# A change to a kernel

A Trainium2 kernel in raw Bass. Each change is traced through the code before it is run; then its result is given, and at the end why.

## The kernel

This version passes the check below. Parts that the changes do not touch are left out, as marked.

~~~python
import concourse.bass as bass
from concourse import mybir
from contextlib import ExitStack
def adaln_moe_two_layers(
    nc: bass.Bass,
    x: bass.AP,
    subj: bass.AP,
    lang: bass.AP,
    c0_w: bass.AP,
    c0_b: bass.AP,
    f0_router: bass.AP,
    f0_gate_up: bass.AP,
    f0_down: bass.AP,
    f0_sh_gate: bass.AP,
    f0_sh_up: bass.AP,
    f0_sh_down: bass.AP,
    c1_w1: bass.AP,
    c1_b1: bass.AP,
    c1_w2: bass.AP,
    c1_b2: bass.AP,
    c1_gamma: bass.AP,
    c1_beta: bass.AP,
# ... lines 23 to 32 left out
):
# ... lines 34 to 37 left out
    ALU = mybir.AluOpType
    ACT = mybir.ActivationFunctionType
    AX = mybir.AxisListType
    ds = bass.ds
    P = 128
    T, H = x.shape
    B = subj.shape[1]
    S = T // B
    NSUB = c0_w.shape[0]
# ... lines 47 to 49 left out
    NLANG = c1_b2.shape[0]
    A = c1_w1.shape[1] // NLANG
    E1, _, F1 = f1_w1.shape
    C1 = F1 // P
    TOP_K = 2
    CAP = min(max(4, -(-TOP_K * 5 * T // (4 * E1))), T)
    SHARED_SCALE = 0.1
    LN_EPS = 1e-5
    BIG = 2.0 ** 120
    TINY = 1.1920929e-07
    NT = T // P
    G = 4
    NG = NT // G
    GB = G * P // S
    GP = G * P
    QB = P // S
    NBLK = NT + E0 - 1
    NBLKP = -(-NBLK // 4) * 4
    U = 2
    UP = U * P
    GPE = CAP // UP
    NQ = E1 * GPE
    ROW = H + 1
    FAR = 65536
    DROP = 16384
    HID = NLANG * A
    NCH = -(-HID // P)
    TAIL = HID - (NCH - 1) * P
    LASTK = TAIL + NLANG
    KROWS = [P] * (NCH - 1) + [LASTK]
    assert CAP % UP == 0 and TAIL % 32 == 0 and NG % 2 == 0 and E1 % 2 == 0 and GPE % 2 == 1
    rows0 = nc.dram_tensor("rows0", (NBLKP * P, ROW), fp32).ap()
    back0 = nc.dram_tensor("back0", (T, H), fp32).ap()
    rows1 = nc.dram_tensor("rows1", (E1 * CAP, ROW), fp32).ap()
    back1 = nc.dram_tensor("back1", (TOP_K * T, H), fp32).ap()
# ... lines 85 to 91 left out
    with ctx:
        def sb(name, shape, dt=fp32):
            return ctx.enter_context(nc.sbuf_tensor(name, shape, dt))
        def sem(name):
            return ctx.enter_context(nc.semaphore(name))
        acc = sb("acc", [P, NT, H])
        featT = sb("featT", [P, T])
        disp = sb("disp", [P, NT, ROW])
# ... lines 100 to 124 left out
        sil = sb("sil", [P, C0, GP])
        y0g = [w_dn[:, k * GP:(k + 1) * GP].rearrange("p (i h) -> p i h", h=H) for k in range(4)]
        nrm = [c0w[:, k * GP:(k + 1) * GP].rearrange("p (i h) -> p i h", h=H) for k in range(2)]
        w1r = [w_gu[:, k * F1:(k + 1) * F1] for k in range(2)]
        w2r = [w_gu[:, (2 + k) * F1:(3 + k) * F1].rearrange("p (c h) -> p c h", c=C1) for k in range(2)]
        NX = GPE
        GX = 4 * F1
        grp_x = [w_gu[:, GX + k * U * ROW:GX + (k + 1) * U * ROW].rearrange("p (u r) -> p u r", r=ROW)
                 for k in range(NX)]
        FX = GX + NX * U * ROW
# ... lines 135 to 167 left out
        RT = NT // 4
        assert RT % G == 0
        W = NT * E0
        assert W == NT * TOP_K * E1 and W == 512
        lg = sb("lg", [P, W])
        t1 = sb("t1", [P, W])
# ... lines 174 to 177 left out
        before = sb("before", [P, E1], bf16)
# ... lines 179 to 204 left out
        PS = [ctx.enter_context(nc.psum_tensor(f"PS{i}", [P, 512], fp32)) for i in range(8)]
# ... lines 206 to 242 left out
        pe_dn = sem("pe_dn")
        acc0 = sem("acc0")
        bx_ld = [sem(f"bx_ld{s}") for s in range(4)]
        by_st = [sem(f"by_st{s}") for s in range(4)]
# ... lines 247 to 255 left out
        e_ix = sem("e_ix")
        y0_ld = [sem(f"y0_ld{k}") for k in range(4)]
        x1_done = sem("x1_done")
        b_xt = sem("b_xt")
        b_xc = sem("b_xc")
        b_xl = sem("b_xl")
        b_ws = sem("b_ws")
        b_w1 = sem("b_w1")
        b_rl = sem("b_rl")
        b_w2 = sem("b_w2")
        b_var = sem("b_var")
        b_std = sem("b_std")
        b_nb = sem("b_nb")
        b_nm = sem("b_nm")
        b_nt = sem("b_nt")
        b_xn = sem("b_xn")
        b_lg = sem("b_lg")
        b_lc = sem("b_lc")
        b_rk = sem("b_rk")
        b_bt = sem("b_bt")
        b_tk = sem("b_tk")
        ex_in = sem("ex_in")
        ex_out = sem("ex_out")
        mk1 = sem("mk1")
        pe_rank1 = sem("pe_rank1")
        slots1 = sem("slots1")
        codes0 = sem("codes0")
        codes1 = sem("codes1")
        sc1 = [[sem(f"sc1_{k}{h}") for h in range(2)] for k in range(2)]
        s_gu = sem("s_gu")
        s_sl = sem("s_sl")
        s_dn = sem("s_dn")
        s_ac = sem("s_ac")
        gx_ld = [sem(f"gx_ld{k}") for k in range(NX)]
        gy_st = [sem(f"gy_st{k}") for k in range(2)]
        w_ld = [sem(f"w_ld{k}") for k in range(2)]
        wb_ld = [sem(f"wb_ld{k}") for k in range(2)]
        q_xt = sem("q_xt")
        q_xc = sem("q_xc")
        q_xl = sem("q_xl")
        w_sp = sem("w_sp")
        q_gu = sem("q_gu")
        q_sl = sem("q_sl")
        q_dn = sem("q_dn")
        q_oc = sem("q_oc")
        q_ix = sem("q_ix")
        fy_ld = [sem(f"fy_ld{g}") for g in range(NG)]
        f_sc = sem("f_sc")
        f_ac = sem("f_ac")
        o_st = sem("o_st")
        pool_turn = sem("pool_turn")
        block = ctx.enter_context(nc.Block())
        mm = nc.tensor.matmul
        def at(ap, i):
            return ap[i] if isinstance(i, int) else ap[ds(i, 1)].squeeze(0)
        def tile(buf, i):
            return buf[:, i * P:(i + 1) * P]
        @block.sync
        def _(sp):
            sp.dma_start(acc[:, 0:G, :], x_g[0]).then_inc(x_ld[0], 16)
            sp.dma_start(w0off[:, :], subj).then_inc(ld_small, 16)
            sp.dma_start(subjI[:, :], subj.partition_broadcast(NSUB)).then_inc(ld_tab, 16)
            sp.dma_start(langI[:, :], lang.partition_broadcast(NLANG)).then_inc(ld_tab, 16)
            for dst, src in ((c0bs[:, :], c0_b), (gam[:, :], c1_gamma), (bet[:, :], c1_beta),
                             (rt0[:, :], f0_router), (rt1[:, :], f1_router)):
                sp.dma_start(dst, src).then_inc(ld_tab, 16)
            for g in range(1, NG):
                sp.dma_start(acc[:, g * G:(g + 1) * G, :], x_g[g]).then_inc(x_ld[g], 16)
            sp.dma_start(shg[:, :], f0_sh_gate).then_inc(ld_sh0, 16)
            sp.dma_start(shu[:, :], f0_sh_up).then_inc(ld_sh0, 16)
            sp.dma_start(shd[:, :, :], f0_sh_down.rearrange("(c p) h -> p c h", p=P)).then_inc(ld_sh0, 16)
            sp.wait_ge(poolk, 3)
            zw = ROW * 4
            for r in range(0, NBLKP * P, P * 4):
                sp.dma_start(rows0[r:r + P * 4, :].rearrange("(p a) r -> p (a r)", p=P),
                             zrow[:, 0:zw]).then_inc(zero0, 16)
            sp.dma_start(w_gu[:, :].rearrange("p (e f) -> p e f", e=E0),
                         f0_gate_up.rearrange("e p f -> p e f")).then_inc(ld_gu, 16)
            sp.dma_start(w_dn[:, :].rearrange("p (e c h) -> p e c h", e=E0, c=C0),
                         f0_down.rearrange("e (c p) h -> p e c h", p=P)).then_inc(ld_dn, 16)
            for r in range(0, E1 * CAP, P * 4):
                sp.dma_start(rows1[r:r + P * 4, :].rearrange("(p a) r -> p (a r)", p=P),
                             zrow[:, 0:zw]).then_inc(zero1, 16)
            for r in range(0, TOP_K * T, P * 8):
                sp.dma_start(back1[r:r + P * 8, :].rearrange("(p a) h -> p (a h)", p=P),
                             zrow[:, 0:8 * H]).then_inc(zero1, 16)
            sp.wait_ge(dve_ready, 1)
            sp.dma_start(a_w1[:, 0:HID], c1_w1).then_inc(ld_l1, 16)
            for c in range(NCH - 1):
                sp.dma_start(a_w2[:, c, :], c1_w2[c * P:(c + 1) * P, :]).then_inc(ld_l1, 16)
                sp.dma_start(a_b1[:, c:c + 1], c1_b1[c * P:(c + 1) * P, :]).then_inc(ld_l1, 16)
            c = NCH - 1
            sp.dma_start(a_w2[0:TAIL, c, :], c1_w2[c * P:HID, :]).then_inc(ld_l1, 16)
            sp.dma_start(a_w2[TAIL:LASTK, c, :], c1_b2).then_inc(ld_l1, 16)
            sp.dma_start(a_b1[0:TAIL, c:c + 1], c1_b1[c * P:HID, :]).then_inc(ld_l1, 16)
            sp.dma_start(sw1[:, :], f1_sh_w1).then_inc(ld_l1, 16)
            sp.dma_start(sw2[:, :, :], f1_sh_w2.rearrange("(c p) h -> p c h", p=P)).then_inc(ld_l1, 16)
            sp.dma_start(sb1[:, :], f1_sh_b1).then_inc(ld_l1, 16)
            sp.dma_start(sb2[:, :], f1_sh_b2.partition_broadcast(P)).then_inc(ld_l1, 16)
            def load_block(j, s, first=False):
                if not first:
                    sp.wait_ge(e_xt, j - 3)
                    sp.wait_ge(e_ix, j - 3)
                sp.dma_start(blk_x[s][:, :], at(rows0_b, j)).then_inc(bx_ld[s], 16)
            sp.wait_ge(sc0, 16 * NT)
            for j in range(4):
# ... lines 362 to 367 left out
            for g in range(NG):
                if g >= 4:
                    sp.wait_ge(x1_done, g - 3)
                sp.dma_start(y0g[g % 4], back0_g[g]).then_inc(y0_ld[g % 4], 16)
            def load_weights(e, k, split=None):
                if split is not None:
                    sp.wait_ge(w_sp, split)
                sp.dma_start(w1r[k], at(f1_w1, e)).then_inc(w_ld[k], 16)
            def load_rest(e, k, free_at=None):
                if free_at is not None:
                    sp.wait_ge(q_oc, free_at)
                sp.dma_start(w2r[k], at(f1_w2, e).rearrange("(c p) h -> p c h", p=P)).then_inc(wb_ld[k], 16)
                sp.dma_start(b1r[k][:, :], at(f1_b1, e)).then_inc(wb_ld[k], 16)
                sp.dma_start(b2r[k][:, :], f1_b2[ds(e, 1), :].partition_broadcast(P)).then_inc(wb_ld[k], 16)
            def load_group(m, k, first=False):
                if not first:
                    sp.wait_ge(q_xt, m - (NX - 1))
                    sp.wait_ge(q_ix, m - (NX - 1))
                sp.dma_start(grp_x[k], at(rows1_q, m)).then_inc(gx_ld[k], 16)
# ... lines 387 to 411 left out
            for g in range(NG):
                sp.wait_ge(f_ac, g + 1)
                sp.dma_start(out_g[g], acc[:, g * G:(g + 1) * G, :]).then_inc(o_st, 16)
            sp.wait_ge(o_st, 16 * NG)
        @block.gpsimd
        def _(pool):
            gp = nc.gpsimd
            gp.memset(ident[:, :], 0.0).then_inc(poolk, 1)
            pool.wait_ge(poolk, 1)
            gp.affine_select(out=ident[:, :], in_=ident[:, :], compare_op=ALU.not_equal, fill=1.0,
                             base=0, pattern=[[-1, P]], channel_multiplier=1).then_inc(poolk, 1)
            gp.memset(zrow[:, :], 0.0).then_inc(poolk, 1)
            gp.memset(tri[:, :], -1.0).then_inc(poolk, 1)
            gp.memset(ones_b[:, :], 1.0).then_inc(poolk, 1)
            gp.memset(rst[:, :], 1.0).then_inc(poolk, 1)
            gp.memset(rst1[:, :], 1.0).then_inc(poolk, 1)
            pool.wait_ge(poolk, 7)
            gp.affine_select(out=tri[:, :], in_=tri[:, :], compare_op=ALU.is_ge, fill=0.0,
                             base=0, pattern=[[-1, P]], channel_multiplier=1).then_inc(poolk, 1)
            gp.memset(rst[:, :].rearrange("p (e i) -> p e i", i=NT)[:, :, 0:1], 0.0).then_inc(poolk, 1)
            gp.memset(rst1[:, :].rearrange("p (e i) -> p e i", i=RT)[:, :, 0:1], 0.0).then_inc(poolk, 1)
            gp.iota(rowI[:, :], pattern=[[1, 1]], base=0, channel_multiplier=1).then_inc(poolk, 1)
            gp.iota(codes[:, :], pattern=[[-P, NT]], base=FAR, channel_multiplier=-1,
                    allow_small_or_imprecise_dtypes=True).then_inc(poolk, 1)
            gp.iota(revE[:, :], pattern=[[-1, E0]], base=E0, channel_multiplier=0,
                    allow_small_or_imprecise_dtypes=True).then_inc(poolk, 1)
            gp.iota(baseE[:, :], pattern=[[CAP, E1]], base=-DROP, channel_multiplier=0,
                    allow_small_or_imprecise_dtypes=True).then_inc(poolk, 1)
            gp.iota(jrow[:, :], pattern=[[P, NBLKP]], base=0, channel_multiplier=0,
                    allow_small_or_imprecise_dtypes=True).then_inc(poolk, 1)
            gp.iota(colL[:, 0:HID], pattern=[[1, NLANG], [0, A]], base=0, channel_multiplier=0,
                    allow_small_or_imprecise_dtypes=True).then_inc(poolk, 1)
            gp.iota(colL[:, HID:NCH * P], pattern=[[1, NCH * P - HID]], base=0, channel_multiplier=0,
                    allow_small_or_imprecise_dtypes=True).then_inc(poolk, 1)
            gp.memset(ones_f[:, :], 1.0).then_inc(poolk, 1)
            gp.memset(epsc[:, :], LN_EPS).then_inc(poolk, 1)
            pool.wait_ge(poolk, 19)
            gp.tensor_copy(disp[:, :, H:ROW], codes[:, :].unsqueeze(2)).then_inc(codes0, 1)
            pool.wait_ge(zero0, 16 * (NBLKP // 4))
            pool.wait_ge(slots0, 1)
            pool.wait_ge(codes0, 1)
            for t in range(NT):
                if t % G == 0:
                    pool.wait_ge(scaled, t + G)
                gp.indirect_dma_start(rows0, bass.IndirectOffsetOnAxis(ap=slot[:, 0, t:t + 1], axis=0),
                                      disp[:, t, :], None, bounds_check=NBLKP * P - 1,
                                      oob_is_err=False).then_inc(sc0, 16)
            last_token = pool.to_reg(T - 1)
            with pool.Fori(0, NBLKP // 8) as it:
                for c in range(8):
                    s = c % 4
                    pool.wait_ge(e_oc, it * 8 + (c + 1))
                    pool.sem_inc(pool_turn)
                    gp.indirect_dma_start(back0, bass.IndirectOffsetOnAxis(ap=blk_i[c][:, 0:1], axis=0),
                                          blk_y[s][:, :], None, bounds_check=last_token,
                                          oob_is_err=False).then_inc(by_st[s], 16)
            pool.wait_ge(zero1, 16 * (E1 * CAP // (4 * P) + TOP_K * T // (8 * P)))
            HT = NT // 2
            for k in range(TOP_K):
                for t in range(NT):
                    if k == 0 and t % RT == 0:
                        pool.wait_ge(slots1, t // RT + 1)
                        pool.wait_ge(b_tk, (t + RT) // G)
                    if k == 1 and t == 0:
                        pool.wait_ge(slots1, NT // RT + 1)
                    gp.indirect_dma_start(rows1, bass.IndirectOffsetOnAxis(ap=slot[:, k, t:t + 1], axis=0),
                                          disp[:, t, :], None, bounds_check=E1 * CAP - 1,
                                          oob_is_err=False).then_inc(sc1[k][t // HT], 16)
                    if (k, t) in ((0, NT - 8), (1, HT - 8)):
                        h = k
                        pool.wait_ge(sc1[0][h], 16 * HT)
                        half = slice(h * HT, (h + 1) * HT)
                        gp.tensor_scalar(disp[:, half, H:ROW], codes[:, half].unsqueeze(2), float(-T), None,
                                         ALU.add).then_inc(codes1, 1)
                        pool.wait_ge(codes1, h + 1)
            last_row = pool.to_reg(TOP_K * T - 1)
            with pool.Fori(0, E1 // 2) as it:
                for v in range(2 * GPE):
                    k = v % 2
                    pool.wait_ge(q_oc, it * (2 * GPE) + (v + 1))
                    pool.sem_inc(pool_turn)
                    for u in range(U):
                        gp.indirect_dma_start(back1, bass.IndirectOffsetOnAxis(ap=grp_i[v % NX][:, u:u + 1], axis=0),
                                              grp_y[k][:, u, :], None, bounds_check=last_row,
                                              oob_is_err=False).then_inc(gy_st[k], 16)
        @block.scalar
        def _(eng):
            sc = nc.scalar
            def cp(dst, src):
                return sc.activation(dst, src, ACT.Copy)
            eng.dma_start(c0w[:, :].rearrange("p (s h) -> p s h", s=NSUB),
                          c0_w.rearrange("s p h -> p s h")).then_inc(ld_c0w, 16)
            eng.preload_act_table(ACT.Sigmoid)
            def copy_x(n):
                eng.wait_ge(pe_xt, n + 1)
                cp(xT[n % 2][:, :], PS[0][:, :]).then_inc(xT_done, 1)
            copy_x(0)
            for n in range(NG + 1):
                if n < NG:
                    if n + 1 < NG:
                        copy_x(n + 1)
                    for b in range(2):
                        eng.wait_ge(pe_c, QB * n + b + 1)
                        cp(condS[b * S:(b + 1) * S, :, :],
                           PS[1 + b][0:S, :].rearrange("p (i h) -> p i h", h=H)).then_inc(condA, 1)
                if n >= 1:
                    eng.wait_ge(pe_tok, n)
# ... lines 519 to 535 left out
            def copy_xT(j, k):
                eng.wait_ge(e_xt, j + 1)
                cp(blk_xT[k][:, :], PS[5 + k][:, 0:P]).then_inc(e_xc, 1)
            def silu(j, k):
                eng.wait_ge(e_gu, j + 1)
                sc.activation(blk_s[k][:, :], PS[k][:, 0:F0], ACT.Silu).then_inc(e_sl, 1)
            def copy_aT(j, k):
                eng.wait_ge(e_ta, j + 1)
                cp(blk_aT[k][:, :], PS[2 + k][:, 0:F0]).then_inc(e_at, 1)
            def act_stage(j, k, first=False, last=False):
                if not last:
                    copy_xT(j + 1, 1 - k)
                silu(j, k)
                if not first:
                    copy_aT(j - 1, 1 - k)
# ... lines 551 to 560 left out
            def copy_x1(n):
                eng.wait_ge(b_xt, n + 1)
                cp(xh[n % 2][:, :], PS[0][:, :]).then_inc(b_xc, 1)
            def copy_rows(m):
                eng.wait_ge(b_bt, m + 1)
                cp(disp[:, m * G:(m + 1) * G, 0:H],
                   PS[6][:, :].rearrange("p (i h) -> p i h", h=H)).then_inc(b_tk, 1)
            def shared1_silu(n):
                for c in range(C1):
                    eng.wait_ge(s_gu, C1 * n + c + 1)
                    eng.wait_ge(b_w2, NG)
                    if n >= 2:
                        eng.wait_ge(s_dn, n - 1)
                    sc.activation(act[n % 2][:, c, :], PS[c][:, :], ACT.Silu,
                                  bias=sb1[:, c:c + 1]).then_inc(s_sl, 1)
# ... lines 576 to 605 left out
            def q_copy(q, q_slot):
                eng.wait_ge(q_xt, q + 1)
                cp(xh[q_slot][:, 0:UP], PS[0][:, 0:UP]).then_inc(q_xc, 1)
            def q_silu(q, k, e, biases=None):
                if biases is not None:
                    eng.wait_ge(wb_ld[e], biases)
                for c in range(C1):
                    if c % 2 == 0:
                        eng.wait_ge(q_gu, q * (C1 // 2) + (c // 2 + 1))
                    sc.activation(act[k][:, c, 0:UP], PS[1 + k * (C1 // 2) + c // 2][:, (c % 2) * UP:(c % 2 + 1) * UP],
                                  ACT.Silu, bias=b1r[e][:, c:c + 1]).then_inc(q_sl, 1)
            def q_stage(q, b, it48=0, last=False):
                if not last:
                    q_copy(q + 1, (b + 1) % 2)
                q_silu(q, b % 2, b // GPE % 2,
                       it48 + (b // (2 * GPE) + 1) * 48 if b % GPE == 0 else None)
# ... lines 622 to 635 left out
        def _(dve):
            v = nc.vector
            chain = [0]
            def link(ins):
                chain[0] += 1
                ins.then_inc(dch, 1)
                dve.wait_ge(dch, chain[0])
            def bc(ap, shape):
                return ap.to_broadcast(shape)
# ... lines 645 to 662 left out
            def first_max(vals, ne, keys, out, i0, n):
                shape = [P, n, ne]
                w3 = lambda a: a[:, i0 * ne:(i0 + n) * ne].rearrange("p (i e) -> p i e", e=ne)
                top, best = m1[:, i0:i0 + n], m3[:, i0:i0 + n]
                link(v.tensor_reduce(top, w3(vals), AX.X, ALU.max))
                link(v.tensor_tensor(w3(keys), w3(vals), bc(top.unsqueeze(2), shape), ALU.is_equal))
                link(v.tensor_tensor(w3(keys), w3(keys), bc(revE[:, E0 - ne:E0].unsqueeze(1), shape), ALU.mult))
                link(v.tensor_reduce(best, w3(keys), AX.X, ALU.max))
                link(v.tensor_tensor(out, w3(keys), bc(best.unsqueeze(2), shape), ALU.is_equal))
# ... lines 672 to 674 left out
            for n in range(NG + 1):
                if n >= 1:
                    m = n - 1
                    dve.wait_ge(pe_ht, n)
                    v.tensor_tensor(featT[:, m * GP:n * GP].rearrange("p (b s) -> p b s", s=S),
                                    PS[5][:, :].rearrange("p (b s) -> p b s", s=S),
                                    bc(c0bT[:, m * GB:n * GB].unsqueeze(2), [P, GB, S]),
                                    ALU.add).then_inc(hT_done, 1)
                if n < NG:
                    for b in range(2, 4):
# ... lines 685 to 693 left out
            def glu0(n):
                for c in range(C0):
                    dve.wait_ge(sil_done, C0 * n + c + 1)
                    dve.wait_ge(pe_gu, 2 * C0 * n + 2 * c + 2)
                    if n >= 2:
                        dve.wait_ge(pe_dn, n - 1)
                    v.tensor_tensor(act[n % 2][:, c, :], PS[2 * c + 1][:, :], sil[:, c, :],
                                    ALU.mult).then_inc(act_done, 1)
            def add0(n):
                dve.wait_ge(pe_dn, n + 1)
                a = acc[:, n * G:(n + 1) * G, :]
                v.tensor_tensor(a, a, PS[4][:, :].rearrange("p (i h) -> p i h", h=H), ALU.add).then_inc(acc0, 1)
            v.engine_nop().then_inc(mx0, 1)
            link(v.tensor_tensor_scan(seen[:, :], rst[:, :], mask[:, :], 0.0, ALU.mult, ALU.add))
            v.engine_nop().then_inc(mk0, 1)
            glu0(0)
            dve.wait_ge(pe_rank0, 1)
            link(v.tensor_scalar(padI[:, :], PS[6][:, 0:E0], float(P - 1), None, ALU.add))
            link(v.tensor_scalar(padI[:, :], padI[:, :], P.bit_length() - 1, P.bit_length() - 1,
                                 ALU.arith_shift_right, ALU.arith_shift_left))
            link(v.tensor_copy(padF[:, :], padI[:, :]))
            link(v.tensor_tensor_scan(endE[:, :], ones_f[:, :], padF[:, :], 0.0, ALU.mult, ALU.add))
            link(v.tensor_tensor(padF[:, :], endE[:, :], padF[:, :], ALU.subtract))
            link(v.tensor_tensor(et(t3[:, :], NT), et(PS[5][:, :], NT),
                                 bc(padF[:, :].unsqueeze(2), [P, E0, NT]), ALU.add))
            link(v.tensor_tensor(t3[:, :], t3[:, :], mask[:, :], ALU.mult))
            link(v.tensor_reduce(slotF[:, 0, :], by_t(t3[:, :], NT), AX.X, ALU.add))
            v.tensor_copy(slot[:, 0, :], slotF[:, 0, :]).then_inc(slots0, 1)
            link(v.tensor_tensor(cmpj[:, :, :], bc(jrow[:, :].unsqueeze(2), [1, NBLKP, E0 - 1]),
                                 bc(endE[0:1, 0:E0 - 1].unsqueeze(1), [1, NBLKP, E0 - 1]), ALU.is_ge))
            link(v.tensor_reduce(bexp[:, :], cmpj[:, :, :], AX.X, ALU.add))
            v.tensor_scalar(w_at[:, 0:NBLKP, 0], bexp[:, :], float(F0x2), None, ALU.mult)
            v.tensor_scalar(w_at[:, 2:NBLKP + 2, 1], bexp[:, :], float(C0 * H), None, ALU.mult).then_inc(blocks0, 1)
            for n in range(1, NG + 1):
                if n < NG:
                    glu0(n)
                add0(n - 1)
            def index(c, turn):
                dve.wait_ge(bx_ld[c % 4], turn * 32 + (c // 4 + 1) * 16)
                v.tensor_scalar(blk_i[c][:, :], blk_x[c % 4][:, H:ROW], -1.0, float(FAR), ALU.mult,
                                ALU.add).then_inc(e_ix, 1)
            def glu(j, k):
                dve.wait_ge(e_sl, j + 1)
                v.tensor_tensor(blk_a[k][:, :], PS[k][:, F0:F0x2], blk_s[k][:, :], ALU.mult).then_inc(e_ac, 1)
            def result(j, s, stored=None):
                dve.wait_ge(e_dn, j + 1)
                if stored is not None:
                    dve.wait_ge(by_st[s], stored)
                v.tensor_copy(blk_y[s][:, :], PS[4 if s % 2 == 0 else 7][:, 0:H]).then_inc(e_oc, 1)
            def dve_stage(j, c, turn=0, stored=None):
                index(c, turn)
                glu(j, c % 2)
                if not (isinstance(j, int) and j < 2):
                    result(j - 2, (c - 2) % 4, stored)
            for j in range(8):
                dve_stage(j, j, stored=16 if j >= 6 else None)
            with dve.Fori(0, NBLKP // 8 - 1) as it:
                for c in range(8):
                    dve_stage(it * 8 + (8 + c), c, it + 1, it * 32 + 16 * ((c + 2) // 4 + 1))
            for j in range(NBLKP - 2, NBLKP):
                result(j, j % 4, 16 * (j // 4))
            dve.wait_ge(acc0, NG)
            def residual(n):
                dve.wait_ge(y0_ld[n % 4], 16 * (n // 4 + 1))
                a = acc[:, n * G:(n + 1) * G, :]
                v.tensor_tensor(a, a, y0g[n % 4], ALU.add).then_inc(x1_done, 1)
            WE = NT * E1
            L3 = [P, NT, E1]
            def choice_slots(k, i0, n, pos):
                cols = slice(k * WE + i0 * E1, k * WE + (i0 + n) * E1)
                link(v.scalar_tensor_tensor(out=keep[:, cols], in0=pos, scalar=float(CAP), in1=mask[:, cols],
                                            op0=ALU.is_lt, op1=ALU.mult))
                link(v.tensor_tensor(et(t3[:, cols], n), et(pos, n), bc(baseE[:, :].unsqueeze(2), [P, E1, n]),
                                     ALU.add))
                if k == 0:
                    v.engine_nop().then_inc(b_rk, 1)
                link(v.tensor_tensor(t3[:, cols], t3[:, cols], keep[:, cols], ALU.mult))
                link(v.tensor_reduce(slotF[:, k, i0:i0 + n], by_t(t3[:, cols], n), AX.X, ALU.add))
                v.tensor_scalar(slot[:, k, i0:i0 + n], slotF[:, k, i0:i0 + n], float(DROP), None,
                                ALU.add).then_inc(slots1, 1)
            def first_choices(r):
                cols = slice(r * RT * E1, (r + 1) * RT * E1)
                first_max(lg, E1, t2, by_t(mask[:, cols], RT), r * RT, RT)
                link(v.tensor_tensor_scan(seen[:, cols], rst1[:, :], mask[:, cols], 0.0, ALU.mult, ALU.add))
                v.engine_nop().then_inc(mk1, 1)
            def first_slots(r):
                dve.wait_ge(pe_rank1, r + 1)
                last = et(seen[:, r * RT * E1:(r + 1) * RT * E1], RT)[:, :, RT - 1]
                if r == 0:
                    link(v.tensor_copy(before[:, :], last))
                else:
                    link(v.tensor_tensor(before[:, :], before[:, :], last, ALU.add))
                choice_slots(0, r * RT, RT, PS[7][:, WE:WE + RT * E1])
            def x1_low(n):
                dve.wait_ge(b_xc, n + 1)
                if n >= 2:
                    dve.wait_ge(b_w1, NCH * (n - 1))
                v.tensor_tensor(xl[n % 2][:, :], PS[0][:, :], xh[n % 2][:, :].bitcast(fp32),
                                ALU.subtract).then_inc(b_xl, 1)
            dve.wait_ge(ld_l1, 16 * (2 * (NCH - 1) + 8))
            link(v.tensor_copy(a_w1h[:, :], a_w1[:, :]))
            v.tensor_tensor(a_w1l[:, :], a_w1[:, :], a_w1h[:, :].bitcast(fp32), ALU.subtract).then_inc(b_ws, 1)
            residual(0)
            x1_low(0)
            residual(1)
            for n in range(NG + 3):
                if n + 1 < NG:
                    x1_low(n + 1)
                if n + 2 < NG:
                    residual(n + 2)
                if 1 <= n < NG + 1:
                    m = n - 1
                    k = m % 2
                    dve.wait_ge(b_w2, n)
                    dve.wait_ge(x1_done, n)
                    if m >= 2:
                        dve.wait_ge(b_nt, m - 1)
                    link(v.tensor_tensor(nrm[k][:, :, :], PS[4][:, :].rearrange("p (i h) -> p i h", h=H),
                                         acc[:, m * G:(m + 1) * G, :], ALU.add))
                    for i in range(G):
                        ins = v.bn_stats(bn6[:, i, :], nrm[k][:, i, :])
                    link(ins)
                    for i in range(G):
                        ins = v.bn_aggr(mv[:, i, :], bn6[:, i, :])
                    ins.then_inc(b_var, 1)
                if 2 <= n < NG + 2:
                    g = n - 2
                    dve.wait_ge(b_nt, g + 1)
                    f3 = featT[:, g * GP:(g + 1) * GP].rearrange("p (b s) -> p b s", s=S)
                    link(v.tensor_tensor(f3, PS[5][:, :].rearrange("p (b s) -> p b s", s=S),
                                         bc(gamT[:, g * GB:(g + 1) * GB].unsqueeze(2), [P, GB, S]), ALU.mult))
                    v.tensor_tensor(f3, f3, bc(betT[:, g * GB:(g + 1) * GB].unsqueeze(2), [P, GB, S]),
                                    ALU.add).then_inc(b_xn, 1)
                if (n - 3) * G % RT == 0 and n > 3:
                    first_slots((n - 3) * G // RT - 1)
                if 1 <= n < NG + 1:
                    dve.wait_ge(b_std, n)
                    link(v.reciprocal(rstd[k][:, :], rstd[k][:, :]))
                    v.scalar_tensor_tensor(out=nmr[k][:, :], in0=mv[:, :, 0], scalar=-1.0, in1=rstd[k][:, :],
                                           op0=ALU.mult, op1=ALU.mult).then_inc(b_nb, 1)
                if n >= 3:
                    m = n - 3
                    dve.wait_ge(b_lg, m + 1)
                    v.tensor_copy(lg[:, m * G * E1:(m + 1) * G * E1], PS[7][:, 0:G * E1]).then_inc(b_lc, 1)
                    if (m + 1) * G % RT == 0:
                        dve.wait_ge(b_lc, m + 1)
                        first_choices((m + 1) * G // RT - 1)
            def add1(n):
                dve.wait_ge(s_dn, n + 1)
                a = acc[:, n * G:(n + 1) * G, :]
                link(v.scalar_tensor_tensor(out=a, in0=PS[4][:, :].rearrange("p (i h) -> p i h", h=H),
                                            scalar=SHARED_SCALE, in1=a, op0=ALU.mult, op1=ALU.add))
                v.tensor_tensor(a, a, bc(sb2[:, :].unsqueeze(1), [P, G, H]), ALU.add).then_inc(s_ac, 1)
            link(v.tensor_reduce(m1[:, :], te(lg[:, 0:WE], E1), AX.X, ALU.max))
            v.tensor_tensor(te(t1[:, 0:WE], E1), te(lg[:, 0:WE], E1), bc(m1[:, :].unsqueeze(2), L3),
                            ALU.subtract).then_inc(ex_in, 1)
            first_slots(NT // RT - 1)
            dve.wait_ge(ex_out, 1)
            link(v.tensor_reduce(m1[:, :], te(t1[:, 0:WE], E1), AX.X, ALU.add))
            link(v.reciprocal(m1[:, :], m1[:, :]))
            link(v.tensor_tensor(te(lg[:, 0:WE], E1), te(t1[:, 0:WE], E1), bc(m1[:, :].unsqueeze(2), L3), ALU.mult))
            parts = lambda a: a.rearrange("p (r e i) -> p r i e", e=E1, i=RT)
            rie = lambda a: a.rearrange("p (r i e) -> p r i e", e=E1, i=RT)
            link(v.tensor_scalar(rie(t2[:, 0:WE]), parts(mask[:, 0:WE]), -1.0, 1.0, ALU.mult, ALU.add))
            link(v.tensor_tensor(t2[:, 0:WE], lg[:, 0:WE], t2[:, 0:WE], ALU.mult))
            first_max(t2, E1, t1, by_t(mask[:, WE:2 * WE], NT), 0, NT)
            link(v.tensor_tensor_scan(seen[:, WE:2 * WE], rst[:, 0:WE], mask[:, WE:2 * WE], 0.0, ALU.mult, ALU.add))
            v.engine_nop().then_inc(mk1, 1)
            link(v.tensor_scalar(sb2[:, :], sb2[:, :], SHARED_SCALE, None, ALU.mult))
            add1(0)
            dve.wait_ge(pe_rank1, NT // RT + 1)
            link(v.tensor_scalar(cnt1[:, :], PS[6][:, 0:E1], float(CAP), None, ALU.min))
            link(v.tensor_tensor(et(t1[:, 0:WE], NT), et(PS[5][:, 0:WE], NT), bc(cnt1[:, :].unsqueeze(2), [P, E1, NT]),
                                 ALU.add))
            choice_slots(1, 0, NT, t1[:, 0:WE])
            add1(1)
            add1(2)
            link(v.tensor_tensor(rie(t2[:, 0:WE]), parts(keep[:, 0:WE]), rie(lg[:, 0:WE]), ALU.mult))
            link(v.tensor_tensor(te(t2[:, WE:2 * WE], E1), by_t(keep[:, WE:2 * WE], NT), te(lg[:, 0:WE], E1), ALU.mult))
            link(v.tensor_reduce(wk[:, :, :], t2[:, :].rearrange("p (k i e) -> p k i e", k=TOP_K, e=E1), AX.X, ALU.add))
            link(v.tensor_tensor(m1[:, :], wk[:, 0, :], wk[:, 1, :], ALU.add))
            link(v.tensor_scalar(m1[:, :], m1[:, :], TINY, None, ALU.max))
            link(v.reciprocal(m1[:, :], m1[:, :]))
            link(v.tensor_tensor(wk[:, :, :], wk[:, :, :], bc(m1[:, :].unsqueeze(1), [P, TOP_K, NT]), ALU.mult))
            for n in range(3, NG):
                add1(n)
            def q_index(k, turn):
                dve.wait_ge(gx_ld[k], turn * 16 + 16)
                v.tensor_scalar(grp_i[k][:, :], grp_x[k][:, :, H], -1.0, float(FAR), ALU.mult,
                                ALU.add).then_inc(q_ix, 1)
            def q_low(q, k):
                dve.wait_ge(q_xc, q + 1)
                v.tensor_tensor(xl[k][:, 0:UP], PS[0][:, 0:UP], xh[k][:, 0:UP].bitcast(fp32),
                                ALU.subtract).then_inc(q_xl, 1)
            def split_weights(k, loaded, e2):
                dve.wait_ge(w_ld[k], loaded)
                v.tensor_copy(w1h[k][:, :], w1r[k]).then_inc(w_sp, 1)
                dve.wait_ge(w_sp, e2 + 1)
                v.tensor_tensor(w1l[k][:, :], w1r[k], w1h[k][:, :].bitcast(fp32), ALU.subtract).then_inc(w_sp, 1)
            def q_result(q, k, e, turn=None):
                dve.wait_ge(q_dn, q + 1)
                if turn is not None:
                    dve.wait_ge(gy_st[k], turn * (16 * U))
                v.tensor_tensor(grp_y[k][:, :, :], PS[5 + k][:, 0:UP].rearrange("p (u h) -> p u h", h=H),
                                bc(b2r[e][:, :].unsqueeze(1), [P, U, H]), ALU.add).then_inc(q_oc, 1)
            def q_stage(q, b, it2=0, itg=0, it4=0, it16=0):
                if not (isinstance(q, int) and q + 2 >= NQ):
                    q_index((b + 2) % NX, it2 + (b + 2) // NX)
                    q_low(q + 2, b % 2)
                q_result(q, b % 2, b // GPE % 2, itg + b // 2 if b >= 2 else None)
                if b % (2 * GPE) == 1:
                    split_weights(1, it16 + 16 * (b // (2 * GPE) + 1), it4 + (b // (2 * GPE) * 4 + 2))
                if b % (2 * GPE) == GPE + 1 and not (isinstance(q, int) and q + GPE >= NQ):
                    split_weights(0, it16 + 16 * (b // (2 * GPE) + 2), it4 + (b // (2 * GPE) * 4 + 4))
            split_weights(0, 16, 0)
# ... lines 909 to 919 left out
            for g in range(NG):
                dve.wait_ge(fy_ld[g], 16 * TOP_K)
                for i in range(G):
                    t = g * G + i
                    ins = v.scalar_tensor_tensor(out=acc[:, t, :], in0=back[0][g][:, i, :], scalar=wk[:, 0, t:t + 1],
                                                 in1=acc[:, t, :], op0=ALU.mult, op1=ALU.add)
                link(ins)
                dve.wait_ge(f_sc, g + 1)
                a = acc[:, g * G:(g + 1) * G, :]
                v.tensor_tensor(a, a, back[1][g], ALU.add).then_inc(f_ac, 1)
        @block.tensor
        def _(pe):
            def tr(dst, src, k=P):
                return nc.tensor.transpose(dst, src, ident[0:k, 0:k])
            def x_in(n):
                pe.wait_ge(x_ld[n], 16)
                if n >= 1:
                    pe.wait_ge(xT_done, n)
                for i in range(G):
                    last = tr(tile(PS[0], i), acc[:, n * G + i, :])
                last.then_inc(pe_xt, 1)
            pe.wait_ge(poolk, 2)
# ... lines 942 to 988 left out
            def shared0_up(n):
                for c in range(C0):
                    for w, b in ((shg, 2 * c), (shu, 2 * c + 1)):
                        if n >= 1:
                            pe.wait_ge(act_done, C0 * (n - 1) + c + 1)
                        mm(PS[b][:, :], w[:, c * P:(c + 1) * P], featT[:, n * GP:(n + 1) * GP],
                           start=True, stop=True).then_inc(pe_gu, 1)
            def shared0_down(n):
                pe.wait_ge(act_done, C0 * (n + 1))
                if n >= 1:
                    pe.wait_ge(acc0, n)
                for i in range(G):
                    for c in range(C0):
                        last = mm(tile(PS[4], i), tile(act[n % 2][:, c, :], i), shd[:, c, :],
                                  start=c == 0, stop=c == C0 - 1)
                last.then_inc(pe_dn, 1)
# ... lines 1005 to 1015 left out
            def x_tr(j, s, turn, k):
                pe.wait_ge(bx_ld[s], turn * 16 + 16)
                tr(PS[5 + k][:, 0:P], blk_x[s][:, 0:H]).then_inc(e_xt, 1)
            def gate_up(j, k, off):
                pe.wait_ge(e_xc, j + 1)
                mm(PS[k][:, :], blk_xT[k][:, :], w_gu[:, ds(off, F0x2)], start=True, stop=True).then_inc(e_gu, 1)
            def a_tr(j, k):
                pe.wait_ge(e_ac, j + 1)
                for c in range(C0):
                    last = tr(tile(PS[2 + k], c), tile(blk_a[k], c))
                last.then_inc(e_ta, 1)
            def down(j, k, off, first=False):
                pe.wait_ge(e_at, j + 1)
                if not first:
                    pe.wait_ge(e_oc, j - 1)
                for c in range(C0):
                    last = mm(PS[4 if k == 0 else 7][:, 0:H], blk_aT[k][:, c * P:(c + 1) * P],
                              w_dn[:, ds(off + c * H, H)], start=c == 0, stop=c == C0 - 1)
                last.then_inc(e_dn, 1)
            def offsets(j, n):
                _, vals = nc.values_load_multi_w_load_instructions(
                    w_at[0:1, ds(j, n), :].rearrange("o j k -> o (j k)"), engines=(mybir.EngineType.PE,), min_val=0,
                    max_val=(E0 - 1) * max(F0x2, C0 * H),
                    skip_runtime_bounds_check_because="a count of at most E0 - 1, times the stride")
                return vals[0::2], [nc.s_assert_within(
                    v, 0, (E0 - 1) * C0 * H, skip_runtime_bounds_check_because="the down weights' stride")
                    for v in vals[1::2]]
            pe.wait_ge(acc0, NG)
            pe.wait_ge(blocks0, 1)
            pe.wait_ge(slots0, 1)
# ... lines 1046 to 1048 left out
            def pe_stages(j0, turn, offs_g, offs_d):
                for i in range(len(offs_g)):
                    j = j0 + i
                    static = isinstance(j, int)
                    if not (static and j == NBLKP - 1):
                        x_tr(j + 1, (i + 1) % 4, turn + (i + 1) // 4, (i + 1) % 2)
                    gate_up(j, i % 2, offs_g[i])
                    if not (static and j < 2):
                        down(j - 2, i % 2, offs_d[i], first=static and j < 4)
                    if not (static and j < 1):
                        a_tr(j - 1, (i + 1) % 2)
            x_tr(0, 0, 0, 0)
# ... lines 1061 to 1070 left out
            def x1_in(n):
                pe.wait_ge(x1_done, n + 1)
                if n >= 1:
                    pe.wait_ge(b_xl, n)
                for i in range(G):
                    last = tr(tile(PS[0], i), acc[:, n * G + i, :])
                last.then_inc(b_xt, 1)
            WE = NT * E1
            def rank1(r):
                cols = slice(r * RT * E1, (r + 1) * RT * E1)
                pos = PS[7][:, WE:WE + RT * E1]
                pe.wait_ge(mk1, r + 1)
                pe.wait_ge(b_lc, (r + 1) * RT // G)
                mm(pos, tri[:, :], mask[:, cols], start=True, stop=False)
                last = mm(pos, ones_b[:, :], seen[:, cols], start=False, stop=r == 0)
                if r:
                    last = mm(pos.rearrange("p (e i) -> p e i", i=RT), ones_b[:, :],
                              before[:, :].unsqueeze(2).to_broadcast([P, E1, RT]), start=False, stop=True)
                last.then_inc(pe_rank1, 1)
            def shared1_up(n):
                for c in range(C1):
                    if n >= 1:
                        pe.wait_ge(s_sl, C1 * (n - 1) + c + 1)
                    mm(PS[c][:, :], sw1[:, c * P:(c + 1) * P], featT[:, n * GP:(n + 1) * GP],
                       start=True, stop=True).then_inc(s_gu, 1)
            pe.wait_ge(b_ws, 1)
            x1_in(0)
            for n in range(NG + 3):
                if n == NG + 1:
                    pe.wait_ge(b_xl, NG)
                    pe.wait_ge(b_rl, NCH * NG)
                    pe.wait_ge(b_var, NG)
                    shared1_up(0)
                if n + 1 < NG:
                    x1_in(n + 1)
                if n < NG:
                    pe.wait_ge(b_xl, n + 1)
                    if n >= 1:
                        pe.wait_ge(b_rl, NCH * n)
                    for c in range(NCH):
                        cols = slice(c * P, (c + 1) * P)
                        mm(PS[1 + c][:, :], a_w1h[:, cols], xh[n % 2][:, :], start=True, stop=False)
                        mm(PS[1 + c][:, :], a_w1h[:, cols], xl[n % 2][:, :], start=False, stop=False)
                        mm(PS[1 + c][:, :], a_w1l[:, cols], xh[n % 2][:, :], start=False, stop=False)
                        mm(PS[1 + c][:, :].rearrange("p (b s) -> p b s", s=S), other[:, cols],
                           hot1b[:, n * GB:(n + 1) * GB].unsqueeze(2).to_broadcast([NLANG, GB, S]),
                           start=False, stop=True).then_inc(b_w1, 1)
                if 1 <= n < NG + 1:
                    m = n - 1
                    pe.wait_ge(b_rl, NCH * n)
                    if m >= 1:
                        pe.wait_ge(b_var, m)
                    for i in range(G):
                        for c in range(NCH):
                            last = mm(tile(PS[4], i), tile(act[m % 2][0:KROWS[c], c, :], i),
                                      a_w2[0:KROWS[c], c, :], start=c == 0, stop=c == NCH - 1)
                    last.then_inc(b_w2, 1)
                if (n - 3) * G % RT == 0 and n > 3:
                    rank1((n - 3) * G // RT - 1)
                if 2 <= n < NG + 2:
                    m = n - 2
                    pe.wait_ge(b_nm, m + 1)
                    if m >= 1:
                        pe.wait_ge(b_xn, m)
                    for i in range(G):
                        last = tr(tile(PS[5], i), nrm[m % 2][:, i, :])
                    last.then_inc(b_nt, 1)
                if n >= 3:
                    m = n - 3
                    pe.wait_ge(b_xn, m + 1)
                    if m >= 1:
                        pe.wait_ge(b_lc, m)
                        if m * G >= RT:
                            pe.wait_ge(b_rk, m * G // RT)
                        pe.wait_ge(b_tk, m)
                    for i in range(G):
                        last = mm(PS[7][:, i * E1:(i + 1) * E1], tile(featT, m * G + i), rt1[:, :],
                                  start=True, stop=True)
                    last.then_inc(b_lg, 1)
                    for i in range(G):
                        last = tr(tile(PS[6], i), tile(featT, m * G + i))
                    last.then_inc(b_bt, 1)
            def shared1_down(n):
                pe.wait_ge(s_sl, C1 * (n + 1))
                if n >= 1:
                    pe.wait_ge(s_ac, n)
                for i in range(G):
                    for c in range(C1):
                        last = mm(tile(PS[4], i), tile(act[n % 2][:, c, :], i), sw2[:, c, :],
                                  start=c == 0, stop=c == C1 - 1)
                last.then_inc(s_dn, 1)
            shared1_down(0)
            rank1(NT // RT - 1)
            shared1_up(1)
            shared1_up(2)
            pe.wait_ge(b_tk, NG)
            pe.wait_ge(mk1, NT // RT + 1)
            mm(PS[6][:, 0:E1], ones_b[:, :], before[:, :], start=True, stop=True)
            mm(PS[5][:, 0:WE], tri[:, :], mask[:, WE:2 * WE], start=True, stop=False)
            mm(PS[5][:, 0:WE], ones_b[:, :], seen[:, WE:2 * WE], start=False, stop=True).then_inc(pe_rank1, 1)
            shared1_down(1)
            for n in range(3, NG):
                shared1_up(n)
                shared1_down(n - 1)
            shared1_down(NG - 1)
            def q_tr(k, turn):
                pe.wait_ge(gx_ld[k], turn * 16 + 16)
                for u in range(U):
                    last = tr(tile(PS[0], u), grp_x[k][:, u, 0:H])
                last.then_inc(q_xt, 1)
            def q_up(q, k, e):
                for c in range(C1):
                    y = PS[1 + k * (C1 // 2) + c // 2][:, (c % 2) * UP:(c % 2 + 1) * UP]
                    high, low = (w[e][:, c * P:(c + 1) * P] for w in (w1h, w1l))
                    mm(y, high, xh[k][:, 0:UP], start=True, stop=False)
                    mm(y, high, xl[k][:, 0:UP], start=False, stop=False)
                    last = mm(y, low, xh[k][:, 0:UP], start=False, stop=True)
                    if c % 2 == 1:
                        last.then_inc(q_gu, 1)
            def q_down(q, k, e, first=False):
                pe.wait_ge(q_sl, q * C1 + C1)
                if not first:
                    pe.wait_ge(q_oc, q - 1)
                for u in range(U):
                    for c in range(C1):
                        last = mm(PS[5 + k][:, u * P:(u + 1) * P], act[k][:, c, u * P:(u + 1) * P],
                                  w2r[e][:, c, :], start=c == 0, stop=c == C1 - 1)
                last.then_inc(q_dn, 1)
            def q_stage(q, w, e, we, k, turn, weights=None, first=False, last=False):
                pe.wait_ge(q_xl, q + 1)
                if not last:
                    q_tr(k, turn)
                if weights is not None:
                    pe.wait_ge(w_sp, weights)
                q_up(q, w, e)
                if not (isinstance(q, int) and q == 0):
                    q_down(q - 1, 1 - w, we, first=first)
            def q_args(b, it2=0, it4=0):
                return (b % 2, b // GPE % 2, (b - 1) // GPE % 2, (b + 1) % NX, it2 + (b + 1) // NX,
                        it4 + 2 * (b // GPE + 1) if b % GPE == 0 else None)
# ... lines 1211 to 1220 left out
def kernel(**inputs):
# ... lines 1222 to 1261 left out
    args = [nc.dram_tensor(f"in_{k}", a.shape, mybir.dt.from_np(a.dtype), kind="ExternalInput").ap()
            for k, a in arrays.items()]
    res = nc.dram_tensor("out_x", (nb * ns, h), mybir.dt.float32, kind="ExternalOutput").ap()
# ... lines 1265 to 1268 left out
~~~

## The check

Each version is built for the chip and then run in the instruction-level simulator with its race detector on. The run must end, and the outputs must be finite and agree with the reference within bounds. A version can fail by a data race, a semaphore race, a deadlock, NaN or inf, wrong values, a read of memory that it has not written, or a refusal by the build. The simulator fills memory that was never written with NaN and refuses most reads of bytes that still belong to an earlier tile. The race detector takes semaphore waits and drains, with what follows from them, as order. Queue order serves between TensorE's matmuls and transposes, except in the row-tile case below; on another engine it does not order a compute instruction's write after an earlier compute instruction's read, whatever the distance. It also counts as data races, when nothing orders them, two engines on one PSUM bank and 32-partition quadrant, reads included; two matmuls from different row tiles of one tiling mode into one bank and quadrant; and two Pool instructions in which different Q7 cores both read or both write the same 16 partitions, the cores being counted from each operand's start partition. A wait on an engine's compute instruction covers its earlier compute instructions. Most reads of SBUF or PSUM bytes last written under another tensor's name are refused, padding included.

## Change 1, to the kernel above

~~~diff
--- before.py
+++ after.py
@@ -308,6 +308,10 @@
         mm = nc.tensor.matmul
         def at(ap, i):
             return ap[i] if isinstance(i, int) else ap[ds(i, 1)].squeeze(0)
+        def residual(ops, eng, n):
+            eng.wait_ge(y0_ld[n % 4], 16 * (n // 4 + 1))
+            a = acc[:, n * G:(n + 1) * G, :]
+            ops.tensor_tensor(a, a, y0g[n % 4], ALU.add).then_inc(x1_done, 1)
         def tile(buf, i):
             return buf[:, i * P:(i + 1) * P]
         @block.sync
@@ -465,6 +469,10 @@
                     gp.indirect_dma_start(back0, bass.IndirectOffsetOnAxis(ap=blk_i[c][:, 0:1], axis=0),
                                           blk_y[s][:, :], None, bounds_check=last_token,
                                           oob_is_err=False).then_inc(by_st[s], 16)
+            pool.wait_ge(acc0, NG)
+            pool.wait_ge(x1_done, 2)
+            for n in range(2, NG):
+                residual(gp, pool, n)
             pool.wait_ge(zero1, 16 * (E1 * CAP // (4 * P) + TOP_K * T // (8 * P)))
             HT = NT // 2
             for k in range(TOP_K):
@@ -753,10 +761,6 @@
             for j in range(NBLKP - 2, NBLKP):
                 result(j, j % 4, 16 * (j // 4))
             dve.wait_ge(acc0, NG)
-            def residual(n):
-                dve.wait_ge(y0_ld[n % 4], 16 * (n // 4 + 1))
-                a = acc[:, n * G:(n + 1) * G, :]
-                v.tensor_tensor(a, a, y0g[n % 4], ALU.add).then_inc(x1_done, 1)
             WE = NT * E1
             L3 = [P, NT, E1]
             def choice_slots(k, i0, n, pos):
@@ -793,14 +797,14 @@
             dve.wait_ge(ld_l1, 16 * (2 * (NCH - 1) + 8))
             link(v.tensor_copy(a_w1h[:, :], a_w1[:, :]))
             v.tensor_tensor(a_w1l[:, :], a_w1[:, :], a_w1h[:, :].bitcast(fp32), ALU.subtract).then_inc(b_ws, 1)
-            residual(0)
+            for n in range(2):
+                residual(v, dve, n)
             x1_low(0)
-            residual(1)
             for n in range(NG + 3):
                 if n + 1 < NG:
                     x1_low(n + 1)
-                if n + 2 < NG:
-                    residual(n + 2)
+                if (n - 3) * G % RT == 0 and n > 3:
+                    first_slots((n - 3) * G // RT - 1)
                 if 1 <= n < NG + 1:
                     m = n - 1
                     k = m % 2
@@ -824,8 +828,6 @@
                                          bc(gamT[:, g * GB:(g + 1) * GB].unsqueeze(2), [P, GB, S]), ALU.mult))
                     v.tensor_tensor(f3, f3, bc(betT[:, g * GB:(g + 1) * GB].unsqueeze(2), [P, GB, S]),
                                     ALU.add).then_inc(b_xn, 1)
-                if (n - 3) * G % RT == 0 and n > 3:
-                    first_slots((n - 3) * G // RT - 1)
                 if 1 <= n < NG + 1:
                     dve.wait_ge(b_std, n)
                     link(v.reciprocal(rstd[k][:, :], rstd[k][:, :]))
@@ -1121,11 +1123,13 @@
                     if m >= 1:
                         pe.wait_ge(b_var, m)
                     for i in range(G):
+                        if i == 2 and (n - 3) * G % RT == 0 and n > 3:
+                            rank1((n - 3) * G // RT - 1)
                         for c in range(NCH):
                             last = mm(tile(PS[4], i), tile(act[m % 2][0:KROWS[c], c, :], i),
                                       a_w2[0:KROWS[c], c, :], start=c == 0, stop=c == NCH - 1)
                     last.then_inc(b_w2, 1)
-                if (n - 3) * G % RT == 0 and n > 3:
+                elif (n - 3) * G % RT == 0 and n > 3:
                     rank1((n - 3) * G // RT - 1)
                 if 2 <= n < NG + 2:
                     m = n - 2
~~~

### Trace

1. The diff, in order.
 - `residual(ops, eng, n)` moves to the outer scope. It touches `y0_ld`, `acc`, `y0g` and `x1_done`.
 - Pool gains `wait_ge(acc0, NG)`, `wait_ge(x1_done, 2)` and residuals 2..NG-1, placed after the block scatter loop and before the `zero1` wait.
 - The DVE `residual` is removed. DVE keeps n=0,1, both before `x1_low(0)`, and loses `residual(n + 2)` in the loop.
 - DVE `first_slots` moves from after the `b_xn` block to just after `x1_low(n + 1)`.
 - PE `rank1` moves between tiles 1 and 2 of the PS[4] matmuls when n < NG+1. Otherwise it keeps its place through `elif`.

2. Sizes. The asserts give NT*E0 = 512, E0 = 2*E1 and RT = NT/4, a multiple of 4. T is not printed, so NT=32 (NG=8, E1=8, RT=8) serves as a trial. In this case WE=256 and `rank1` writes PS[7] columns 256..319.

3. Legality of the Pool instruction. `acc[:, n*G:(n+1)*G, :]` and `y0g` (a view of `w_dn`) are both SBUF. The operands start at partition 0 and there is no PSUM operand. Each Q7 core keeps its own 16 partitions, and successive residuals touch different groups, so no core reads another's output. `ALU`, `acc` and `y0g` are in the outer scope when the function is called.

4. Can `x1_done` be met by the wrong increments, now that two engines raise it? DVE raises it to 1 and 2. Pool raises it only after `pool.wait_ge(x1_done, 2)`, so values 1 and 2 are always DVE's. Value n+1 for n ≥ 2 is Pool's residual n, and a wait on a Pool compute instruction covers its earlier compute instructions. There is no semaphore race.

5. The `y0g` ring. Load 4 waits for `x1_done` ≥ 1 (residual 0, DVE), and load 5 waits for 2. Load 6 waits for 3, which is Pool's residual 2, the reader of slot 2. Pool's residual 4 waits for `y0_ld[0]` ≥ 32. For the last group with NG=8, load 7 waits for 4 (residual 3) and residual 7 waits for `y0_ld[3]` ≥ 32. Successive loads on one `y0_ld[k]` are separated by the residual that waited for the earlier load. Both the data and the counts are ordered.

6. Who wrote and read `acc` before Pool writes it? `add0` on DVE wrote it, and `acc0` ≥ NG covers that. Older readers are covered by `x1_done` ≥ 2, since DVE's residual 1 follows all of DVE's earlier work and waits.

7. Readers after Pool. `x1_in(n)` has `pe.wait_ge(x1_done, n + 1)`. The DVE norm of group m=n-1 has `dve.wait_ge(x1_done, n)`, exactly m+1. At n=NG, DVE waits for NG, so all Pool residuals precede `add1`. The same wait puts Pool's `y0g` reads before any later DVE work and whatever depends on it. Other later users of `w_dn` stand in lines left out.

8. Could Pool stall the rest? Residual 2 needs DVE's residuals 0 and 1, which need loads 0 and 1 and `ld_l1`. The scatters that fill `back0` are issued before these new waits. SP issues every y0 load before the layer-1 weights, and each load needs only a residual four groups older. The printed layer-1 `range(NG + 3)` loops on DVE and PE wait for no `sc1`, so dispatch coming later blocks none of them. The chain advances.

9. `rank1` timing. For NT=32 the trips with n > 3 are n=5, 7 and 9 (r=0,1,2). n=9=NG+1 takes the `elif`, since `1 <= n < NG + 1` fails, so none is lost or doubled. `mk1` r+1 is raised by `first_choices(r)` in DVE trip n-1: for r=0 and NT=32 that is trip 4, m=1, (m+1)*4=8. `b_lc` ≥ (r+1)*RT/G = 2 is also met in trip 4.

10. Is there a cycle between `first_slots` at the top of trip n and `rank1` in the middle of PE trip n? Before `rank1`, PE needs `b_xl` n+1 from `x1_low(n)` in DVE trip n-1, `b_var` ≥ n-1 from DVE trip n-1, and `x1_done` n+2 from Pool. It also needs `b_rl` NCH*n from the scalar engine, whose lines are partly left out. The moved DVE wait previously sat behind `dve.wait_ge(b_w2, n)`, which needs that same `b_rl`. DVE's `x1_low(n + 1)` still precedes `first_slots`, and its `b_xc` comes from `x1_in(n + 1)`, issued before `rank1`. At n=9 `shared1_up(0)` waits for `b_var` ≥ 8, given in DVE trip 8. No cycle shows.

11. PSUM. Does `rank1` amid the PS[4] groups break an accumulation? It runs before tile 2's first c, when tiles 0 and 1 are closed, and its `start=True` acts on bank PS[7]. The Trainium skill's PSUM page limits the clearing to the bank written, so PS[4] keeps its bits. The outer `last` is untouched by `rank1`'s own local. In PS[7], DVE's earlier `lg` copies are finished through the `b_lc` wait. DVE then reads `pos` while PE works on PS[4] and PS[5]. PE returns to PS[7] after `pe.wait_ge(b_rk, m * G // RT)`: at n=5, m=2, value 1, raised after both linked reads.

12. Side buffers of `first_slots`. `before` is overwritten after `pe_rank1` ≥ r+1. The next `rank1` waits for `mk1` r+2, from choices issued a later trip, so it sees the new `before`. `keep`, `t3`, `slotF` and `slot` use separate columns per r. The new neighbours on DVE are `x1_low` (writes `xl`) and the norm (writes `nrm`), which share no bytes with them.

13. Did the moved block's links protect `mv` or `rstd`? `bn_aggr` in trip n+1 overwrites `mv`, read by the unlinked `scalar_tensor_tensor` of trip n. The `link` on the `nrm` addition in trip n+1 still comes between and covers it. The read of `rstd` follows `b_std` as before.

14. Weighing. No fault is found on the printed lines. The riskiest new access is Pool's in-place write of `acc` against DVE and PE readers. It is closed by `pool.wait_ge(x1_done, 2)` with the readers' `x1_done` waits. The left-out scalar loop and later `w_dn` users leave a small doubt. The forecast is a pass.

Verdict before the run: it passes the check (chance of passing: 87 in 100).

### Result

The version passed the check.

## Why change 1 passed

A near version deadlocked:

~~~text
DeadlockException: Deadlock detected!
simulate(): machine quiescent with 18 timeline(s) still parked — deadlock:
  core 0 I-1295: parked on SemWait { wait: SyncWait { sync_type: semaphore, id: 185, ant_name: Some("b_bt"), wait_mode: sem_ge_imm, wait_value: Some(7), wait_reg: None }, receive_overhead_ns: 8 }
  core 0 I-210: parked on SemWait { wait: SyncWait { sync_type: semaphore, id: 195, ant_name: Some("sc1_01"), wait_mode: sem_ge_imm, wait_value: Some(256), wait_reg: None }, receive_overhead_ns: 0 }
[cut]
~~~

From that version to this one:

~~~diff
--- before.py
+++ after.py
@@ -1130,4 +1130,6 @@
                                       a_w2[0:KROWS[c], c, :], start=c == 0, stop=c == NCH - 1)
                     last.then_inc(b_w2, 1)
+                elif (n - 3) * G % RT == 0 and n > 3:
+                    rank1((n - 3) * G // RT - 1)
                 if 2 <= n < NG + 2:
                     m = n - 2
~~~

The fragile place is `rank1` moved inside `if 1 <= n < NG + 1`. The message's `wait_value: Some(256)` on `sc1_01` fits `16 * HT`, so HT=16, NT=32, NG=8, RT=8. `rank1` is then due at n=5, 7 and 9. Trips 5 and 7 issue it between the PS[4] tiles; n=9 equals NG+1, fails that `if`, and is served only by `elif (n - 3) * G % RT == 0 and n > 3:`.

Without the `elif`, `pe_rank1` stays at 2. By the code, DVE's `first_slots(2)` waits for 3 and never raises the third `b_rk`. PE at n=9, m=6, stops at `pe.wait_ge(b_rk, m * G // RT)` with value 3, before the transposes whose last one increments `b_bt`. The message's wait for `b_bt` ≥ 7 matches `copy_rows(6)`. The wait for `sc1_01` ≥ 256 is likely downstream too: Pool stops at `slots1` ≥ 3, so that half is never scattered. The DVE and PE waits do not appear in the printed part of the message.

Every count that some engine waits for must be produced, by some trip, including the trips outside the branch, or outside the loop. The Pool residuals hold through `pool.wait_ge(x1_done, 2)` and the readers' `x1_done` waits.

On a chip. No chip run of this version is shown, and a pass in the simulator leaves that open.

The trace in hindsight. The forecast was right, and step 9 decided it: it found n=9 outside the range and the `elif` serving it. Step 8 is false in "SP issues every y0 load before the layer-1 weights": the printed `ld_l1` loads, `a_w1` to `sb2`, precede the `back0_g` loads, and load 4 needs residual 0, which needs `ld_l1`. Step 10 is false in listing "`x1_done` n+2 from Pool" among the needs before `rank1` and in `x1_in(n + 1)` "issued before `rank1`": true at n=5, but at n=7 n+1 equals NG and neither exists. Step 7 left later `w_dn` users, and step 10 the scalar loop, on left-out lines; the pass settles those for the simulator. The shape in step 2 was a trial; the message fits NT=32.

To carry over. When a call shared by several trips moves inside a branch with a narrower range, list its trips and check that those outside the branch still issue it, then follow the semaphore count it feeds to the other engines' waits.
